# A change to a kernel

A Trainium2 kernel in raw Bass. Each change is traced through the code before it is run; then its result is given, and at the end why.

## The inputs

The reference program's inputs, by name, type and shape:

~~~text
x: float32 [16, 256, 256]
ctx_1024: float32 [16, 256, 256]
mask_BxSxS2_bf0: bool [16, 256, 256]
mask_SxS_ik1: int32 [256, 256]
L0_xattn_Wq: float32 [256, 1024]
L0_xattn_bq: float32 [1024]
L0_xattn_Wk: float32 [256, 1024]
L0_xattn_bk: float32 [1024]
L0_xattn_Wv: float32 [256, 1024]
L0_xattn_bv: float32 [1024]
L0_xattn_Wo: float32 [1024, 256]
L0_xattn_bo: float32 [256]
L0_xattn_gamma: float32 [256]
L0_xattn_beta: float32 [256]
L1_xattn_q_w: float32 [256, 256]
L1_xattn_q_b: float32 [256]
L1_xattn_k_w: float32 [256, 256]
L1_xattn_k_b: float32 [256]
L1_xattn_v_w: float32 [256, 256]
L1_xattn_v_b: float32 [256]
L1_xattn_o_w: float32 [256, 256]
L1_xattn_o_b: float32 [256]
L1_xattn_cq_w: float32 [256, 256]
L1_xattn_cq_b: float32 [256]
L1_xattn_ck_w: float32 [256, 256]
L1_xattn_ck_b: float32 [256]
L1_xattn_cv_w: float32 [256, 256]
L1_xattn_cv_b: float32 [256]
L1_xattn_co_w: float32 [256, 256]
L1_xattn_co_b: float32 [256]
L1_xattn_lin1_w: float32 [256, 1024]
L1_xattn_lin1_b: float32 [1024]
L1_xattn_lin2_w: float32 [1024, 256]
L1_xattn_lin2_b: float32 [256]
L1_xattn_ln1_g: float32 [256]
L1_xattn_ln1_b: float32 [256]
L1_xattn_ln2_g: float32 [256]
L1_xattn_ln2_b: float32 [256]
L1_xattn_ln3_g: float32 [256]
L1_xattn_ln3_b: float32 [256]
~~~

## The kernel

This version passes the check below. Parts that the changes do not touch are left out, as marked.

~~~python
from contextlib import ExitStack
import numpy as np
import concourse.bass as bass
from concourse import mybir
ALU = mybir.AluOpType
ACT = mybir.ActivationFunctionType
AXIS = mybir.AxisListType
F32 = mybir.dt.float32
F32R = mybir.dt.float32r
BF16 = mybir.dt.bfloat16
I32 = mybir.dt.int32
U8 = mybir.dt.uint8
P = 128
BATCH, TOK, D = 16, 256, 256
TT, DT = TOK // P, D // P
HEADS = 16
PAIRS, QUADS = HEADS // 2, HEADS // 4
DH0, DH1 = 64, D // HEADS
INNER = HEADS * DH0
FF = 1024
SLOT = 32
HALF = 64
# ... lines 23 to 30 stand in the diff
STREAM = {**dict.fromkeys(("columns", "mask_in"), "x"),
          **dict.fromkeys(("A", "q", "k", "v", "kc", "vc", "wo", "mask", "ln0", "x_in", "res0", "save_c"), "a"),
          **dict.fromkeys(("B", "x1T", "ks", "qs", "vs", "os", "res1"), "b"),
          **dict.fromkeys(("C", "ln1", "x2T", "qc", "res2", "value_c"), "c"),
          **dict.fromkeys(("oc", "ln2", "x3T", "h", "hd", "y", "ln3", "res3", "store"), "m")}
LN_STEPS = {"ln0": 1, "ln1": 1, "ln2": 1, "ln3": 3}
NEXT = {"a": "b", "b": "c", "c": "m"}
LAST = {"a": 1, "b": 2, "b2": 1, "c": 3, "c2": 2, "c3": 1, "m": 4, "m2": 3, "m3": 2, "m4": 1}
HOME = {"c3": "B"}
class Line:
# ... lines 41 to 47 left out
    def advance(self, jobs):
        g, pairs, steps = self.places, self.pairs, self.steps
        if g - 1 in pairs:
            steps.append(("R",) + pairs[g - 1])
        if g - BLOCKS in pairs:
            steps.append(("D",) + pairs[g - BLOCKS])
        steps.extend(jobs)
        old = pairs.get(g - LAG - 1)
        quad = old and old[1] % 2 and (old[0], old[1] // 2, old[2])
        if quad:
            steps.append(("W",) + quad)
        if g in pairs:
            steps.append(("X",) + pairs[g])
        if quad:
            steps.append(("AV",) + quad)
        self.places += 1
def schedule(present, carried):
    def step(kind, name, i=0, stream=None):
        return kind, name, i, stream or STREAM[name]
    job = lambda name, i=0, stream=None: step("J", name, i, stream)
    half = lambda name: step("H", name)
    ln = lambda name: step("LN", name)
    res = lambda name, i: step("N", name, i)
    dma = lambda what, s: ("DMA", what, s, STREAM[s])
    io = lambda name: step("IO", name)
# ... lines 73 to 75 left out
    order = [(name, 2 * q + j) for name, q in
             zip("AAABCBACBBCC", (0, 1, 2, 0, 0, 1, 3, 1, 2, 3, 2, 3)) for j in range(2)]
    first = [job("q", 0, "x"), job("k", 0, "x"), job("q", 1, "x"), job("k", 1, "x")]
    wo = [half("wo"), job("wo"), ln("ln0")]
    os = [job("os")]
    closed = "c" in present
# ... lines 82 to 115 stand in the diff
    steps += here(head)
    line = Line(steps, carried)
    for o in order:
        if STREAM[o[0]] in present:
            line.score(*step("S", *o)[1:])
            line.advance(here(after[o]))
# ... lines 122 to 129 stand in the diff
    steps = []
    job = lambda stream, name, i=0: ("J", name, i, stream)
    half = lambda stream, name: ("H", name, 0, stream)
    ln = lambda stream, name: ("LN", name, 0, stream)
    res = lambda stream, name, i: ("N", name, i, stream)
    dma = lambda stream, what, s: ("DMA", what, s, stream)
    io = lambda stream, name: ("IO", name, 0, stream)
# ... lines 137 to 195 stand in the diff
            if stream == "c3" and p == 0:
# ... lines 197 to 204 stand in the diff
              io("m3", "store"), job("m4", "h", 0), job("m4", "hd"), res("m4", "res3", 0), res("m4", "res3", 1),
              job("m4", "h", 1), job("m4", "h", 2), half("m4", "y"), job("m4", "y"), ln("m4", "ln3"), io("m4", "store")]
    return steps
class Body:
    def __init__(self, batches, before=None, base=None):
        self.batches = {s: n for s, n in batches.items() if n is not None}
        self.before = before
        self.base = base or (before.end if before else (0, 0))
        self.present = set(self.batches)
# ... lines 214 to 224 left out
    def place(self, step):
        _, name, p, stream = step
        if ("S", name, p, stream) in self.pairs:
            return self.base[0] + self.pairs.index(("S", name, p, stream))
        return self.base[0] - len(self.before.pairs) + self.before.pairs.index(("S", name, p, STREAM[name]))
    def quad(self, step):
        return self.place(step) // 2
    def pair_at(self, place):
        i = place - self.base[0]
        body = self if i >= 0 else self.before
        pair = body.pairs[i]
        return pair, body.batch(pair)
    def slot(self, step, ring):
        return self.place(step) % ring
# ... lines 239 to 251 left out
def program(nc, io):
    with ExitStack() as ctx:
        def sb(name, shape, dt=F32):
            return ctx.enter_context(nc.sbuf_tensor(name, shape, dt))
        def sem(name):
            return ctx.enter_context(nc.semaphore(name))
        wq0, wk0, wv0 = (sb(n, [P, DT, INNER]) for n in ("wq0", "wk0", "wv0"))
        wo0 = sb("wo0", [P, INNER // P, D])
        w1 = {n: sb("w_" + n, [P, DT, D]) for n in ("q", "k", "v", "o", "cq", "ck", "cv", "co")}
# ... lines 261 to 266 left out
        row = {n: sb("row_" + n, [P, D]) for n in
# ... lines 268 to 271 left out
        own = sb("own", [P, 2])
        mask_u8 = sb("mask_u8", [P, TT, TOK], U8)
        mask_a = sb("mask_a", [P, TT, TOK], BF16)
        mask_b = sb("mask_b", [P, TT, TOK], BF16)
        x_t, c_t = sb("x_t", [P, DT, TOK]), sb("c_t", [P, DT, TOK])
        q0 = sb("q0", [P, PAIRS // 2, TOK])
# ... lines 278 to 288 stand in the diff
        v_next = sb("v_next", [P, TT, D])
        ctx1 = {s: sb("ctx1_" + s, [P, DT, TOK]) for s in "BC"}
        res = {n: sb("res_" + n, [P, TT, D]) for n in ("ln0", "ln1", "ln2", "ln3")}
        x1_t, x2_t, x3_t = sb("x1_t", [P, DT, TOK]), sb("x2_t", [P, DT, TOK]), sb("x3_t", [P, DT, TOK])
        lns = ("ln0", "ln1", "ln2", "ln3")
        stats = {s: sb("stats_" + s, [P, TT, 6]) for s in lns}
# ... lines 295 to 303 left out
        two = lambda t: t[:, :].rearrange("p (a n) -> p a n", a=2)
        w_in = {n: sem("w_in_" + n) for n in ("bias0", "bias_v", "bo0", "out0", "attn1", "mlp", "small", "mask")}
        w_in0 = {n: [sem(f"w_in_{n}0_{i}") for i in range(4)] for n in "qkv"}
        x_in, m_in = sem("x_in"), sem("m_in")
        x_cols_in, c_cols_in = sem("x_cols_in"), sem("c_cols_in")
        out_done = sem("out_done")
# ... lines 310 to 316 stand in the diff
        pool_step = sem("pool_step")
        att = "ABC"
        small = len(col) - 3 + 2 + len(row) - 1 + 3
        SAVES, PARTS, SPREADS = 4, 4, 8
        scored = {s: sem("scored_" + s) for s in att}
        masked = {s: sem("masked_" + s) for s in att}
        exped = {s: sem("exped_" + s) for s in att}
        recipd = {s: sem("recipd_" + s) for s in att}
        normed = {s: sem("normed_" + s) for s in att}
        flipped = sem("flipped")
        landed = [sem(f"landed{i}") for i in range(T_RING)]
        weighed = {s: sem("weighed_" + s) for s in att}
        ctx_out = {s: sem("ctx_out_" + s) for s in att}
        filled = {n: sem("filled_" + n) for n in {**DVE_JOBS, **ACT_JOBS}}
        taken = {n: sem("taken_" + n) for n in {**DVE_JOBS, **ACT_JOBS}}
        q_high = {s: sem("q_high_" + s) for s in "BC"}
        k_high = {s: sem("k_high_" + s) for s in "BC"}
        k_saved = sem("k_saved")
        spread_k = {s: sem("spread_k_" + s) for s in "BC"}
        spread_q = {s: sem("spread_q_" + s) for s in "BC"}
        v_saved, v_loaded = sem("v_saved"), sem("v_loaded")
        k_parts = nc.dram_tensor("k_parts", (BATCH, 2, PARTS, DH1, PAIRS, TOK), F32)
        v_kept = nc.dram_tensor("v_kept", (BATCH, P, TT, D), F32)
        ln_dve = {n: sem("dve_" + n) for n in lns}
        ln_out = {n: sem("out_" + n) for n in lns}
        ln_rstd = {n: sem("rstd_" + n) for n in lns}
        res_ready = {n: sem("ready_" + n) for n in lns}
# ... lines 344 to 350 left out
        def count(b, per, n):
            return b * per + n
# ... lines 353 to 358 left out
        BIAS1 = {"qs": "q", "qc": "cq", "ks": "k", "kc": "ck"}
        def place(p):
            return 4 * (p // 4) + 2 * (p % 2) + (p // 2) % 2
        def score_bank(body, step, i):
            return ps_s[(2 * body.place(step) + i) % 4]
# ... lines 364 to 374 left out
        def _(sp):
            def load_mask(body, step):
# ... lines 377 to 380 left out
                sp.dma_start(mask_u8[:, :, :].unsqueeze(1), m_d[:, bass.ds(b, 1)]).then_inc(m_in, 16)
            def load_residual(body, step):
                b = body.batch(step)
                sp.wait_ge(taken["x1T"], count(b - 1, 1, 1))
                sp.wait_ge(res_ready["ln1"], count(b - 1, 2, 2))
                sp.dma_start(res["ln0"][:, :, :].unsqueeze(1), x_d[:, bass.ds(b, 1)]).then_inc(x_in, 16)
            def load_columns(body, step):
# ... lines 388 to 391 left out
                sp.dma_start(x_t[:, :, :].unsqueeze(1), x_cols[:, bass.ds(b, 1)]).then_inc(x_cols_in, 16)
                for n in ("k", "v", "kc", "vc"):
                    sp.wait_ge(filled[n], count(b - 1, jobs_of(n), jobs_of(n)))
                sp.dma_start(c_t[:, :, :].unsqueeze(1), c_cols[:, bass.ds(b, 1)]).then_inc(c_cols_in, 16)
            def store(body, step):
                b = body.batch(step)
                sp.wait_ge(ln_out["ln3"], count(b, 3, 3))
                sp.dma_start(o_d[:, bass.ds(b, 1)], res["ln3"][:, :, :].unsqueeze(1)).then_inc(out_done, 16)
            def save_cross(body, step):
                b = body.batch(step)
                sp.wait_ge(taken["kc"], count(b, 1, 1))
                for part in range(PARTS):
                    sp.dma_start(k_parts[bass.ds(b, 1), :, part].rearrange("b e r c t -> (r c) b e t"),
                                 k_hl[:, part % 2].unsqueeze(1)).then_inc(k_saved, 16)
                sp.wait_ge(taken["vc"], count(b, 1, 1))
                sp.dma_start(v_kept[bass.ds(b, 1)].rearrange("b p t d -> p b t d"),
                             v_next[:, :, :].unsqueeze(1)).then_inc(v_saved, 16)
            def load_values(body, step):
                b = body.batch(step)
                sp.wait_ge(v_saved, count(b, 16, 16))
                home = HOME.get(step[3], "C")
                if home == "B":
                    sp.wait_ge(weighed["B"], count(b, QUADS, QUADS))
                elif not (isinstance(b, int) and b == 0):
                    sp.wait_ge(weighed["C"], count(b - 1, QUADS, QUADS))
                sp.dma_start(v1[home][:, :, :].unsqueeze(1),
                             v_kept[bass.ds(b, 1)].rearrange("b p t d -> p b t d")).then_inc(v_loaded, 16)
            def home_free(s, b, home):
                if s != home:
                    sp.wait_ge(scored["B"], count(b, HEADS, HEADS))
                elif not (isinstance(b, int) and b == 0):
                    sp.wait_ge(scored[s], count(b - 1, HEADS, HEADS))
            def spread_keys(b):
                sp.wait_ge(taken["ks"], count(b, 1, 1))
                home_free("B", b, "B")
# ... lines 427 to 441 stand in the diff
                for part in range(PARTS):
                    if part % 2 == 0:
                        sp.wait_ge((q_high[s], taken["qs" if s == "B" else "qc"])[part // 2], count(b, 1, 1))
                    for e in range(2):
                        row = HALF * e + DH1 * part
# ... lines 447 to 460 stand in the diff
                cols = slice(i * D, (i + 1) * D)
                for w, n in ((wq0, "q"), (wk0, "k"), (wv0, "v")):
                    sp.dma_start(w[:, :, cols], wide(L0 + "W" + n)[:, :, cols]).then_inc(w_in0[n][i], 16)
                    if i == 0 and n == "q":
                        sp.dma_start(mask_u8[:, :, :], m_d[:, 0]).then_inc(m_in, 16)
                if i == 0:
                    sp.dma_start(res["ln0"][:, :, :], x_d[:, 0]).then_inc(x_in, 16)
                    sp.dma_start(row["bo0"][:, :], io[L0 + "bo"].partition_broadcast(P)).then_inc(w_in["bo0"], 16)
            sp.dma_start(h_t[:, 0:TT, :].bitcast(I32), io["mask_SxS_ik1"].rearrange("(t p) k -> p t k", p=P)
                         ).then_inc(w_in["mask"], 16)
# ... lines 471 to 476 left out
            for n in w1:
                if n in ("o", "co"):
                    by_rows = io[f"{L1}{n}_w"].rearrange("(e g q) n -> e q g n", e=2, q=HALF)
                    for e in range(2):
                        sp.dma_start(w1[n][HALF * e:HALF * (e + 1), :, :], by_rows[e]).then_inc(w_in["attn1"], 16)
                else:
                    sp.dma_start(unsorted.get(n, w1[n])[:, :, :], wide(f"{L1}{n}_w")).then_inc(w_in["attn1"], 16)
# ... lines 484 to 489 left out
            for n in sorted_bias:
                sp.wait_ge(bias_sorted, 16 * DT * len(sorted_bias))
# ... lines 492 to 498 left out
            for n, src in (("g0", L0 + "gamma"), ("b0", L0 + "beta"),
                           ("g1", L1 + "ln1_g"),
                           ("b1", L1 + "ln1_b"), ("g2", L1 + "ln2_g"), ("b2", L1 + "ln2_b"),
                           ("g3", L1 + "ln3_g"), ("b3", L1 + "ln3_b")):
                sp.dma_start(row[n][:, :], io[src].partition_broadcast(P)).then_inc(w_in["small"], 16)
            for n, src in (("o", L1 + "o_b"), ("co", L1 + "co_b"), ("l2", L1 + "lin2_b")):
                sp.dma_start(landing[n], io[src].partition_broadcast(P)).then_inc(w_in["small"], 16)
            sp.dma_start(wl1[:, :, :], wide(L1 + "lin1_w")).then_inc(w_in["mlp"], 16)
# ... lines 507 to 513 stand in the diff
                    elif step[0] == "DMA":
                        what, s, b = step[1], step[2], body.batch(step)
                        home = HOME.get(step[3], s)
                        if what == "q":
                            spread_queries(s, b, home)
# ... lines 519 to 524 left out
        def _(pe):
# ... lines 526 to 530 left out
            def product(out, lhs, rhs):
                n = len(lhs)
                for i in range(n):
                    last = nc.tensor.matmul(out, lhs[i], rhs[i], start=i == 0, stop=i == n - 1)
                return last
            def transposes(ps, src):
                for d in range(DT):
                    for t in range(TT):
                        last = nc.tensor.transpose(ps[:, d, t * P:(t + 1) * P],
                                                   src[:, t, d * P:(d + 1) * P], ident[:, :])
                return last
            def columns_out(ps, w, first, src):
                for m in range(2):
                    c = (first + m) * P
# ... lines 545 to 550 stand in the diff
                    last = product(ps[:, t, :], [src[:, d, t * P:(t + 1) * P] for d in range(n)],
                                   [w[:, d, :] for d in range(n)])
                return last
            def first_half(body, step):
                _, name, _, _ = step
                b = body.batch(step)
                ps = two(bank_of(body, step))
                wait_bank_free(body, ("J",) + step[1:])
                if name == "wo":
                    pe.wait_ge(ctx_out["A"], count(b, QUADS, QUADS))
# ... lines 561 to 563 left out
                else:
                    pe.wait_ge(taken["h"], count(b, 3, 3))
                    pe.wait_ge(taken["hd"], count(b, 1, 1))
                    tokens_out(ps, h_t, wl2, [0])
            def job(body, step):
                _, name, i, _ = step
# ... lines 570 to 572 left out
                first = isinstance(b, int) and b == 0
                ps = two(bank_of(body, step))
                if name not in ("wo", "y"):
                    wait_bank_free(body, step)
                if name in ("q", "k"):
# ... lines 578 to 584 stand in the diff
                        pe.wait_ge(w_in0["v"][i], 16)
                    last = tokens_out(ps, c_t, wv0[:, :, i * D:(i + 1) * D])
# ... lines 587 to 593 stand in the diff
                    last = tokens_out(ps, c_t, w1["cv"])
                elif name == "wo":
                    last = tokens_out(ps, k0_ctx, wo0, [1])
                elif name in ("x1T", "x2T", "x3T"):
                    ln = "ln" + str(int(name[1]) - 1)
                    pe.wait_ge(ln_out[ln], count(b, 1, 1))
# ... lines 600 to 606 stand in the diff
                elif name == "vs":
                    pe.wait_ge(taken["x1T"], count(b, 1, 1))
                    last = tokens_out(ps, x1_t, w1["v"])
                elif name in ("os", "oc"):
                    s = "B" if name == "os" else "C"
                    pe.wait_ge(ctx_out[s], count(b, QUADS, QUADS))
                    last = tokens_out(ps, ctx1[s], w1["o" if name == "os" else "co"])
                elif name in ("h", "hd"):
                    pe.wait_ge(taken["x3T"], count(b, 1, 1))
# ... lines 616 to 621 left out
            def scores(body, step):
                _, s, p, _ = step
                b = body.batch(step)
                if s == "A":
                    pe.wait_ge(taken["q"], count(b, 4, p // 2 + 1))
# ... lines 627 to 647 stand in the diff
                        last = nc.tensor.matmul(two(score_bank(body, step, e))[:, t, :], q[r, t * P:(t + 1) * P], k[r],
                                                start=True, stop=True)
                        if t == TT - 1:
                            last.then_inc(scored[s], 1)
# ... lines 652 to 662 stand in the diff
                if s == "A":
                    pe.wait_ge(taken["v"], count(b, 4, quad + 1))
                elif s == "B":
                    pe.wait_ge(taken["vs"], count(b, 1, 1))
                else:
                    pe.wait_ge(v_loaded, count(b, 16, 16))
                past = body.earlier(step, 1, lambda x: x[0] == "W")
                if past:
                    (_, s0, quad0, _), b0 = past
                    pe.wait_ge(ctx_out[s0], count(b0, QUADS, quad0 + 1))
# ... lines 673 to 694 left out
        def _(act):
# ... lines 696 to 699 left out
            def job(body, step):
                _, name, i, _ = step
                if name not in ACT_JOBS:
                    return
                b = body.batch(step)
                ps = two(bank_of(body, step))
                act.wait_ge(filled[name], count(b, jobs_of(name), i + 1))
                if name == "v":
                    nc.scalar.activation(v0[:, :, i % 2 * D:(i % 2 + 1) * D], ps, ACT.Copy).then_inc(taken[name], 1)
                    return
                if name == "vc":
                    if not (isinstance(b, int) and b == 0):
                        act.wait_ge(v_saved, count(b - 1, 16, 16))
                    nc.scalar.activation(v_next[:, :, :], ps, ACT.Copy).then_inc(taken[name], 1)
                    return
                if name in ("x1T", "x2T", "x3T"):
                    n = str(int(name[1]) - 1)
                    out = {"x1T": x1_t, "x2T": x2_t, "x3T": x3_t}[name]
                    for d in range(DT):
                        last = nc.scalar.activation(out[:, d, :], ps[:, d, :], ACT.Identity,
                                                    bias=col["b" + n][:, d:d + 1],
                                                    scale=col["g" + n][:, d:d + 1])
                    last.then_inc(taken[name], 1)
                    return
                out, bias = (k0_ctx, col["bk0"]) if name == "k" else (h_t, col["l1"])
                for m in range(2):
                    c = 2 * i + m
                    last = nc.scalar.activation(out[:, c, :], ps[:, m, :],
                                                ACT.Relu if name == "h" else ACT.Identity,
                                                bias=bias[:, c:c + 1])
                last.then_inc(taken[name], 1)
            def exps(body, step):
# ... lines 732 to 741 stand in the diff
                    last.then_inc(exped[s], 1)
            def evac_weighed(body, step):
                _, s, quad, _ = step
                b = body.batch(step)
                if s == "A":
                    act.wait_ge(weighed[s], count(b, QUADS, quad + 1))
# ... lines 748 to 754 left out
                elif quad % 2 == 0:
                    act.wait_ge(weighed[s], count(b, QUADS, quad + 1))
# ... lines 757 to 768 left out
        def _(dve):
# ... lines 770 to 772 left out
            dve.wait_ge(out_done, 16)
            nc.vector.memset(mv["ln0"][:, :, :], 0.0).then_inc(dve_const, 1)
            dve.wait_ge(ident_ready, 1)
            for f in range(2):
                last = nc.vector.tensor_reduce(
# ... lines 778 to 787 stand in the diff
                for n, bias in (("b0", "o"), ("b1", "co"), ("b2", "l2")):
                    last = nc.vector.tensor_tensor(row[n][:, :], row[n][:, :], landing[bias], ALU.add)
                last.then_inc(dve_const, 1)
                dve.wait_ge(w_in["mask"], 16)
                nc.vector.tensor_scalar(mask_b[:, :, :], h_t[:, 0:TT, :].bitcast(I32), 0.0, -BIG,
# ... lines 793 to 795 left out
            def held(value):
                return value if isinstance(value, int) else dve.to_reg(value)
            def job(body, step):
                _, name, i, _ = step
                if name == "mask":
                    b = body.batch(step)
                    dve.wait_ge(m_in, count(b, 16, 16))
                    nc.vector.tensor_scalar(mask_a[:, :, :], mask_u8[:, :, :], 0.0, -BIG,
                                            ALU.not_equal, ALU.mult).then_inc(mask_read, 1)
                if name not in DVE_JOBS:
                    return
                b = body.batch(step)
                ps = two(bank_of(body, step))
                dve.wait_ge(filled[name], count(b, jobs_of(name), i + 1))
                if name == "q":
                    bias = col["bq0"][:, 2 * i:2 * i + 2].unsqueeze(2).to_broadcast([P, DT, TOK])
                    nc.vector.tensor_tensor(q0[:, 2 * (i % 2):2 * (i % 2) + 2, :], ps, bias, ALU.add
                                            ).then_inc(taken[name], 1)
                elif name == "vs":
                    nc.vector.tensor_copy(v1["B"][:, :, :], ps).then_inc(taken[name], 1)
                elif name in BIAS1:
                    split(body, step, ps)
                elif name == "hd":
                    for m in range(2):
                        c = FF // P - 2 + m
                        last = nc.vector.tensor_scalar(h_t[:, c, :], ps[:, m, :], col["l1"][:, c:c + 1],
                                                       0.0, ALU.add, ALU.max)
                    last.then_inc(taken[name], 1)
                else:
                    residual(name, b, ps)
            def split(body, step, ps):
# ... lines 827 to 835 left out
                if past:
# ... lines 837 to 839 left out
                    dve.wait_ge(saved, count(b0, n, n))
# ... lines 841 to 849 left out
            def residual(name, b, ps):
# ... lines 851 to 854 left out
                nc.vector.tensor_tensor(y[:, :, :], ps, y[:, :, :], ALU.add).then_inc(taken[name], 1)
# ... lines 856 to 859 left out
                value = held(count(b, 2, 1))
                dve.wait_ge(dve_const, 1)
                dve.wait_ge(ln_dve[ln], value)
# ... lines 863 to 881 left out
            def extremes(body, step):
                _, s, p, _ = step
                b = body.batch(step)
                slot = body.slot(step, P_RING)
                n = body.place(step)
                if n >= P_RING:
# ... lines 888 to 903 stand in the diff
            def reciprocals(body, step):
                _, s, p, _ = step
                slot = body.slot(step, P_RING)
                dve.wait_ge(exped[s], count(body.batch(step), HEADS, 2 * p + 2))
# ... lines 908 to 919 stand in the diff
                if s == "A" or quad % 2 == 0:
                    return
                b = body.batch(step)
                o = quad // 2
                dve.wait_ge(weighed[s], count(b, QUADS, quad + 1))
                dve.wait_ge(ctx_out[s], count(b, QUADS, quad))
# ... lines 926 to 935 left out
        def _(pool):
# ... lines 937 to 942 left out
            def sort_weights():
                pool.wait_ge(w_in["attn1"], 16 * (len(w1) + 2))
# ... lines 945 to 951 left out
            def job(body, step):
                _, name, i, _ = step
                if body.present == {"x", "a"} and (name, i) == ("k", 3):
                    sort_weights()
                if name not in LN_AFTER:
                    return
                ln = LN_AFTER[name]
                b = body.batch(step)
                pool.wait_ge(ln_dve[ln], count(b, 2, 2))
                nc.gpsimd.tensor_tensor(var_eps[ln][:, :], mv[ln][:, :, 1], eps[:, :],
                                        ALU.add).then_inc(ln_rstd[ln], 1)
                pool.wait_ge(ln_rstd[ln], count(b, 2, 1))
                nc.gpsimd.tensor_tensor(rstd[ln][:, :], var_eps[ln][:, :], minus_half[:, :],
                                        ALU.pow).then_inc(ln_rstd[ln], 1)
            def next_residual(body, step):
                _, name, half, _ = step
# ... lines 968 to 982 left out
                if n == 0:
                    pool.wait_ge(x_in, count(b, 16, 16))
# ... lines 985 to 989 left out
            def normalize(body, step):
                _, s, p, _ = step
                slot = body.slot(step, P_RING)
                pool.wait_ge(recipd[s], count(body.batch(step), PAIRS, p + 1))
                for e in range(2):
                    rows = prob[:, slot, e]
                    nc.gpsimd.tensor_tensor(rows, rows, recip[:, slot, e].unsqueeze(2)
                                            .to_broadcast([P, TT, TOK]), ALU.mult).then_inc(normed[s], 1)
# ... lines 998 to 1004 left out
_OUT = (BATCH, TOK, D)
def kernel(**inputs):
    import concourse.bacc as bacc
    from concourse.bass_utils import run_bass_kernel_spmd
    nc = bacc.Bacc("TRN2", target_bir_lowering=False, num_devices=1, dynamic_dma_scratch_size=1024)
# ... lines 1010 to 1015 stand in the diff
    program(nc, io)
    return run_bass_kernel_spmd(nc, [arrays], core_ids=[0]).results[0]["out"]
~~~

## The check

Each version is built for the chip and then run in the instruction-level simulator with its race detector on. The run must end, and the outputs must be finite and agree with the reference within bounds. A version can fail by a data race, a semaphore race, a deadlock, NaN or inf, wrong values, a read of memory that it has not written, or a refusal by the build. The simulator fills memory that was never written with NaN and refuses most reads of bytes that still belong to an earlier tile. The race detector takes semaphore waits and drains, with what follows from them, as order. Queue order serves between TensorE's matmuls and transposes, except in the row-tile case below; on another engine it does not order a compute instruction's write after an earlier compute instruction's read, whatever the distance. It also counts as data races, when nothing orders them, two engines on one PSUM bank and 32-partition quadrant, reads included; two matmuls from different row tiles of one tiling mode into one bank and quadrant; and two Pool instructions in which different Q7 cores both read or both write the same 16 partitions, the cores being counted from each operand's start partition. A wait on an engine's compute instruction covers its earlier compute instructions. Most reads of SBUF or PSUM bytes last written under another tensor's name are refused, padding included.

## Change 1, to the kernel above

~~~diff
--- before.py
+++ after.py
@@ -23,8 +23,8 @@
 EPS = 1e-5
 BIG = 2.0 ** 127
 SCALE = {"A": DH0 ** -0.5, "B": DH1 ** -0.5, "C": DH1 ** -0.5}
-P_RING, B_RING, T_RING = 3, 2, 4
-LAG, BLOCKS = 3, 2
+P_RING, B_RING, T_RING = 3, 2, 2
+LAG, BLOCKS = 4, 2
 DVE_JOBS = {"q": 4, "kc": 1, "wo": 1,
             "qs": 1, "ks": 1, "vs": 1, "os": 1, "qc": 1, "oc": 1, "hd": 1, "y": 1}
 ACT_JOBS = {"k": 4, "v": 4, "vc": 1, "x1T": 1, "x2T": 1, "x3T": 1, "h": 3}
@@ -82,34 +82,35 @@
     late = [job("os", 0, "c")] * bool(carried)
     head = [dma("k", "C"), job("x1T"), job("mask")]
     after = {
-        ("A", 0): late + [dma("k", "B"), job("ks"), dma("q", "B")],
-        ("A", 1): [job("qs"), ln("ln1"), job("v", 0)],
-        ("A", 2): [job("x2T"), job("q", 2), job("qc"), io("value_c")],
-        ("A", 3): [job("k", 2), dma("q", "C"), job("v", 1)],
-        ("A", 4): [job("oc"), job("vs")],
-        ("A", 5): [ln("ln2")],
-        ("B", 0): [job("x3T"), job("v", 2)],
-        ("B", 1): [res("res3", 0), res("res3", 1), job("h", 0)],
-        ("C", 0): [job("hd")],
-        ("C", 1): [job("h", 1), job("q", 3), res("res2", 0), res("res2", 1)],
-        ("B", 2): [],
+        ("A", 0): [job("ks")],
+        ("A", 1): late + [job("qs"), dma("k", "B")],
+        ("A", 2): [job("v", 0), ln("ln1"), job("q", 2), dma("q", "B")],
+        ("A", 3): [job("x2T"), job("k", 2), job("v", 1)],
+        ("A", 4): [job("qc"), job("vs")],
+        ("A", 5): [job("oc"), dma("q", "C")],
+        ("B", 0): [ln("ln2"), io("value_c")],
+        ("B", 1): [job("x3T"), job("v", 2), res("res3", 0), res("res3", 1)],
+        ("C", 0): [job("h", 0)],
+        ("C", 1): [job("hd"), job("q", 3), res("res2", 0), res("res2", 1)],
+        ("B", 2): [job("h", 1)],
         ("B", 3): [res("res1", 0), job("k", 3), job("h", 2)],
         ("A", 6): [half("y"), res("res1", 1)],
-        ("A", 7): [io("x_in")],
-        ("C", 2): [job("y")],
-        ("C", 3): [io("mask_in"), job("kc"), res("res0", 0)],
-        ("B", 4): [job("v", 3), io("save_c"), io("store"), job("vc")],
-        ("B", 5): [io("columns"), ln("ln3")],
-        ("B", 6): [half("wo")] * closed,
-        ("B", 7): [job("wo")] * closed,
-        ("C", 4): [job("k", 0, "x")] * closed,
-        ("C", 5): [job("q", 0, "x")] * closed,
-        ("C", 6): [job("q", 1, "x"), ln("ln0")] * closed,
+        ("A", 7): [],
+        ("C", 2): [job("y"), io("x_in")],
+        ("C", 3): [io("mask_in"), job("kc")],
+        ("B", 4): [job("v", 3), job("vc"), res("res0", 0)],
+        ("B", 5): [io("columns"), io("save_c"), ln("ln3")],
+        ("B", 6): [],
+        ("B", 7): [half("wo")] * closed + [io("store")],
+        ("C", 4): [job("wo")] * closed,
+        ("C", 5): [job("k", 0, "x")] * closed,
+        ("C", 6): [job("q", 0, "x"), job("q", 1, "x"), ln("ln0")] * closed,
         ("C", 7): [job("k", 1, "x")] * closed,
     }
     if present == {"x", "a"}:
-        after = {place: [x for x in jobs if x[1:3] not in (("res0", 0), ("x_in", 0), ("mask_in", 0))] for place, jobs in after.items()}
+        after = {place: [x for x in jobs if x[1:3] not in (("res0", 0), ("x_in", 0), ("mask_in", 0), ("v", 2), ("v", 3))] for place, jobs in after.items()}
         after["A", 0] = [job("k", 1)] + after["A", 0]
+        after["A", 7] = [job("v", 2)]
         head += [res("res0", 0), io("mask_in")]
     if present == {"x"}:
         first = first[:3]
@@ -122,8 +123,8 @@
         else:
             steps += here(after[o])
     if not closed:
-        for _ in range(LAG + 1):
-            line.advance([])
+        for i in range(LAG + 1):
+            line.advance([job("v", 3)] if present == {"x", "a"} and i == 1 else [])
         steps += here(wo + os + first)
     return steps
 def last_schedule(carried):
@@ -137,59 +138,59 @@
     steps += [dma("c", "k", "C"), job("b", "x1T"), job("a", "mask")]
     places = [
         ("A", "a", [
-            [job("c", "os"), job("b", "ks"), dma("b", "k", "B"), ln("c", "ln1")],
-            [job("b", "qs"), dma("b", "q", "B")],
-            [job("c", "x2T"), job("c", "qc"), dma("c", "q", "C"), job("a", "v", 0)],
-            [job("a", "k", 2), job("a", "q", 2)],
-            [job("m", "oc"), job("b", "vs")],
-            [io("c", "value_c"), ln("m", "ln2"), job("a", "k", 3), job("a", "q", 3)],
-            [job("m", "x3T"), job("a", "v", 1), job("a", "v", 2), res("m", "res3", 0)],
-            [job("m", "h", 0), res("m", "res3", 1)]]),
+            [job("b", "ks")],
+            [job("c", "os"), job("b", "qs"), dma("b", "k", "B")],
+            [dma("b", "q", "B"), ln("c", "ln1"), job("a", "v", 0), job("a", "q", 2)],
+            [job("c", "x2T"), job("a", "k", 2)],
+            [job("c", "qc"), job("b", "vs")],
+            [job("m", "oc"), dma("c", "q", "C"), job("a", "k", 3), job("a", "q", 3)],
+            [io("c", "value_c"), ln("m", "ln2"), job("a", "v", 1)],
+            [job("m", "x3T"), job("a", "v", 2), res("m", "res3", 0), res("m", "res3", 1)]]),
         ("B", "b", [
-            [job("a", "v", 3), res("c", "res2", 0)],
-            [job("m", "h", 1), res("c", "res2", 1)],
+            [job("m", "h", 0), res("c", "res2", 0)],
+            [job("a", "v", 3), job("m", "h", 1), res("c", "res2", 1)],
             [job("a", "kc"), res("b", "res1", 0)],
-            [job("m", "hd"), res("b", "res1", 1), io("a", "x_in")],
+            [job("m", "hd"), res("b", "res1", 1)],
+            [job("a", "vc"), io("a", "x_in")],
             [res("a", "res0", 0), half("a", "wo"), job("a", "wo")],
-            [ln("a", "ln0"), job("a", "vc")],
-            [io("a", "save_c"), job("b2", "x1T"), job("m", "h", 2)],
-            [job("b2", "ks"), job("b2", "qs")]]),
+            [io("a", "save_c"), ln("a", "ln0"), job("m", "h", 2)],
+            [job("b2", "x1T")]]),
         ("C", "c", [
-            [dma("b2", "k", "B"), dma("b2", "q", "B")],
-            [half("m", "y")],
-            [job("m", "y")],
+            [half("m", "y"), job("b2", "ks")],
+            [job("b2", "qs"), dma("b2", "k", "B")],
+            [job("m", "y"), dma("b2", "q", "B")],
             [],
-            [job("b", "os"), job("b2", "vs")],
-            [ln("c2", "ln1"), ln("m", "ln3")],
-            [io("m", "store"), job("c2", "x2T")],
-            [job("c2", "qc"), dma("c2", "k", "C")]]),
+            [],
+            [job("b", "os"), job("b2", "vs"), ln("m", "ln3")],
+            [ln("c2", "ln1"), io("m", "store")],
+            [job("c2", "x2T"), dma("c2", "k", "C")]]),
         ("B", "b2", [
+            [job("c2", "qc")],
             [dma("c2", "q", "C")],
             [],
             [],
             [],
             [job("m2", "oc"), io("c2", "value_c")],
             [ln("m2", "ln2")],
-            [job("m2", "x3T"), res("m2", "res3", 0)],
-            [dma("c3", "k", "C"), res("m2", "res3", 1), res("c2", "res2", 0)]]),
+            [job("m2", "x3T"), res("m2", "res3", 0), res("m2", "res3", 1)]]),
         ("C", "c2", [
+            [job("m2", "h", 0), dma("c3", "k", "C"), res("c2", "res2", 0)],
             [res("c2", "res2", 1)],
             [job("m2", "hd"), res("b2", "res1", 0)],
             [res("b2", "res1", 1)],
-            [job("m2", "h", 0)],
+            [job("m2", "h", 1)],
             [job("b2", "os")],
             [ln("c3", "ln1")],
-            [job("c3", "x2T"), job("c3", "qc"), io("c3", "value_c")],
-            [dma("c3", "q", "C"), job("m2", "h", 1)]]),
+            [job("c3", "x2T"), job("c3", "qc"), dma("c3", "q", "C"), io("c3", "value_c")]]),
         ("C", "c3", [
             [],
             [],
             [ln("m2", "ln3")],
             [io("m2", "store")],
+            [],
             [job("m3", "oc")],
             [ln("m3", "ln2")],
-            [job("m3", "x3T"), res("m3", "res3", 0)],
-            [job("m3", "h", 0), res("m3", "res3", 1)]])]
+            [job("m3", "x3T"), res("m3", "res3", 0), res("m3", "res3", 1)]])]
     line = Line(steps, carried)
     for name, stream, jobs in places:
         for p in range(PAIRS):
@@ -197,8 +198,9 @@
                 steps += [job("m2", "h", 2), half("m2", "y"), job("m2", "y")]
             line.score(name, p, stream)
             line.advance(jobs[p])
-    line.advance([job("m3", "h", 1), res("c3", "res2", 0)])
-    line.advance([job("m3", "h", 2), res("c3", "res2", 1)])
+    line.advance([job("m3", "h", 0), res("c3", "res2", 0)])
+    line.advance([job("m3", "h", 1), res("c3", "res2", 1)])
+    line.advance([job("m3", "h", 2)])
     line.advance([job("m3", "hd")])
     line.advance([])
     steps += [job("m4", "oc"), half("m3", "y"), ln("m4", "ln2"), job("m3", "y"), job("m4", "x3T"), ln("m3", "ln3"),
@@ -278,11 +280,11 @@
         k0_ctx = sb("k0_ctx", [P, PAIRS, TOK])
         v0 = sb("v0", [P, TT, INNER // 2])
         prob = sb("prob", [P, P_RING, 2, TT, TOK])
-        blocks = sb("blocks", [P, B_RING, 4, 2 * TT * TT * SLOT])
-        prob_b = sb("prob_b", [P, T_RING, 4, 2 * TT * TT * SLOT])
+        blocks = sb("blocks", [P, B_RING, 4, 2, 2 * TT * TT * SLOT])
+        prob_b = sb("prob_b", [P, T_RING, 4, 2, 2 * TT * TT * SLOT])
         ext, sums, recip = (sb(n, [P, P_RING, 2, TT]) for n in ("ext", "sums", "recip"))
         k_hl, q_hl = sb("k_hl", [P, 2, DT, TOK]), sb("q_hl", [P, 2, DT, TOK])
-        k4 = {s: sb("k4_" + s, [P, 2, PAIRS, TOK], F32R) for s in "BC"}
+        k4 = {s: sb("k4_" + s, [P, PAIRS, TOK], F32R) for s in "BC"}
         q4 = {s: sb("q4_" + s, [P, PAIRS, TOK], F32R) for s in "BC"}
         h_t = sb("h_t", [P, FF // P, TOK])
         v1 = {s: sb("v1_" + s, [P, TT, D]) for s in "BC"}
@@ -310,7 +312,6 @@
         ident_ready = sem("ident_ready")
         dve_const = sem("dve_const")
         own_ready = sem("own_ready")
-        halves_cleared = sem("halves_cleared")
         w_sorted, bias_sorted = sem("w_sorted"), sem("bias_sorted")
         mask_read = sem("mask_read")
         mask_b_ready = sem("mask_b_ready")
@@ -427,15 +428,13 @@
                 for part in range(PARTS):
                     for e in range(2):
                         row = HALF * e + DH1 * part
-                        sp.dma_start(k4["B"][row:row + DH1, e].bitcast(F32), k_hl[:, part % 2, e]
+                        sp.dma_start(k4["B"][row:row + DH1].bitcast(F32), k_hl[:, part % 2, e]
                                      ).then_inc(spread_k["B"], 16)
             def load_keys(b, home):
                 sp.wait_ge(k_saved, count(b, 16 * SAVES, 16 * SAVES))
                 home_free("C", b, home)
-                for e in range(2):
-                    sp.dma_start(k4[home][HALF * e:HALF * (e + 1), e].bitcast(F32),
-                                 k_parts[bass.ds(b, 1)].rearrange("b e a r c t -> e (b a r) c t")[e]
-                                 ).then_inc(spread_k["C"], 16)
+                sp.dma_start(k4[home][:, :, :].bitcast(F32),
+                             k_parts[bass.ds(b, 1)].rearrange("b e a r c t -> (b e a r) c t")).then_inc(spread_k["C"], 16)
             def spread_queries(s, b, home):
                 parts = q_hl if s == "B" else k_hl
                 home_free(s, b, home)
@@ -447,14 +446,15 @@
                         sp.dma_start(q4[home][row:row + DH1].bitcast(F32), parts[:, part // 2, e]
                                      ).then_inc(spread_q[s], 16)
             def exchange(body, step):
-                n = body.place(step)
-                sp.wait_ge(flipped, n + 1)
-                if n >= T_RING:
-                    (_, s0, p0, _), b0 = body.pair_at(n - T_RING)
+                quad = body.quad(step)
+                sp.wait_ge(flipped, 2 * quad + 2)
+                if quad >= T_RING:
+                    (_, s0, p0, _), b0 = body.pair_at(2 * (quad - T_RING))
                     sp.wait_ge(weighed[s0], count(b0, QUADS, p0 // 2 + 1))
                 for q in range(4):
-                    sp.dma_start(prob_b[:, n % T_RING, q, :], blocks[q * SLOT:(q + 1) * SLOT, n % B_RING]
-                                 ).then_inc(landed[n % T_RING], 16)
+                    sp.dma_start(prob_b[:, quad % T_RING, q].rearrange("p j x -> p (j x)"),
+                                 blocks[q * SLOT:(q + 1) * SLOT, quad % B_RING].rearrange("r g j x -> r g (j x)")
+                                 ).then_inc(landed[quad % T_RING], 64 // 4)
             sp.dma_start(x_t[:, :, :], x_cols[:, 0]).then_inc(x_cols_in, 16)
             sp.dma_start(c_t[:, :, :], c_cols[:, 0]).then_inc(c_cols_in, 16)
             for i in range(4):
@@ -507,7 +507,7 @@
             sp.dma_start(wl2[:, :, :], wide(L1 + "lin2_w")).then_inc(w_in["mlp"], 16)
             for body in bodies():
                 for step in body.steps:
-                    if step[0] == "D":
+                    if step[0] == "D" and step[2] % 2:
                         exchange(body, step)
                     elif step[0] == "IO":
                         {"mask_in": load_mask, "x_in": load_residual, "columns": load_columns, "store": store, "save_c": save_cross, "value_c": load_values}[step[1]](body, step)
@@ -545,6 +545,13 @@
                     last = product(ps[:, m, :], [w[:, d, c:c + P] for d in range(DT)],
                                    [src[:, d, :] for d in range(DT)])
                 return last
+            def keys_out(ps, w, first, src):
+                for m in range(2):
+                    c = (first + m) * P
+                    last = product(ps[:, m, :].rearrange("p (k g r) -> p k g r", k=TT, r=SLOT),
+                                   [w[:, d, c:c + P] for d in range(DT)],
+                                   [src[:, d, :].rearrange("p (k r g) -> p k g r", k=TT, r=SLOT) for d in range(DT)])
+                return last
             def tokens_out(ps, src, w, only=range(TT)):
                 n = src.shape[1]
                 for t in only:
@@ -578,7 +585,10 @@
                     pe.wait_ge(x_cols_in if name == "q" else c_cols_in, count(b, 16, 16))
                     if first:
                         pe.wait_ge(w_in0[name][i], 16)
-                    last = columns_out(ps, wq0 if name == "q" else wk0, 2 * i, x_t if name == "q" else c_t)
+                    if name == "q":
+                        last = columns_out(ps, wq0, 2 * i, x_t)
+                    else:
+                        last = keys_out(ps, wk0, 2 * i, c_t)
                 elif name == "v":
                     pe.wait_ge(c_cols_in, count(b, 16, 16))
                     if first:
@@ -587,7 +597,7 @@
                 elif name == "kc":
                     if first:
                         pe.wait_ge(w_sorted, len(unsorted))
-                    last = columns_out(ps, w1["ck"], 0, c_t)
+                    last = keys_out(ps, w1["ck"], 0, c_t)
                 elif name == "vc":
                     if first:
                         pe.wait_ge(w_in["attn1"], 16 * (len(w1) + 2))
@@ -600,7 +610,7 @@
                     last = transposes(ps, res[ln])
                 elif name in ("qs", "ks"):
                     pe.wait_ge(taken["x1T"], count(b, 1, 1))
-                    last = columns_out(ps, w1[BIAS1[name]], 0, x1_t)
+                    last = (keys_out if name == "ks" else columns_out)(ps, w1[BIAS1[name]], 0, x1_t)
                 elif name == "qc":
                     pe.wait_ge(taken["x2T"], count(b, 1, 1))
                     last = columns_out(ps, w1["cq"], 0, x2_t)
@@ -627,21 +637,15 @@
                     pe.wait_ge(taken["k"], count(b, 4, p // 2 + 1))
                     q, k = q0[:, p % 4, :], k0_ctx[:, p, :]
                 else:
-                    pe.wait_ge(halves_cleared, 1)
-                    n = 16 * SPREADS if s == "B" else 32
+                    n = 16 * SPREADS if s == "B" else 16
                     pe.wait_ge(spread_k[s], count(b, n, n))
                     pe.wait_ge(spread_q[s], count(b, 16 * SPREADS, 16 * SPREADS))
                     home = HOME.get(step[3], s)
-                    q, k = q4[home][:, place(p), :], k4[home][:, :, place(p), :]
+                    q, k = q4[home][:, place(p), :], k4[home][:, place(p), :]
                 past = body.earlier(step, 2, lambda x: x[0] == "S")
                 if past:
                     (_, s0, p0, _), b0 = past
                     pe.wait_ge(masked[s0], count(b0, HEADS, 2 * p0 + 2))
-                if s != "A":
-                    for t in range(TT):
-                        nc.tensor.matmul(two(score_bank(body, step, t)), q[:, t * P:(t + 1) * P], k,
-                                         start=True, stop=True).then_inc(scored[s], 1)
-                    return
                 for t in range(TT):
                     for e in range(2):
                         r = slice(HALF * e, HALF * (e + 1))
@@ -652,11 +656,10 @@
             def weigh(body, step):
                 _, s, quad, _ = step
                 b = body.batch(step)
-                first = body.place(("S", s, 2 * quad, step[3]))
-                for n in (first, first + 1):
-                    pe.wait_ge(landed[n % T_RING], 64 * (n // T_RING + 1))
-                by_query = [prob_b[:, n % T_RING].rearrange("p q (e t k r) -> p e k t q r", e=2, t=TT, k=TT)
-                            for n in (first, first + 1)]
+                n = body.quad(("S", s, 2 * quad, step[3]))
+                pe.wait_ge(landed[n % T_RING], 64 * (n // T_RING + 1))
+                by_query = [prob_b[:, n % T_RING, :, j].rearrange("p q (e t k r) -> p e k t q r", e=2, t=TT, k=TT)
+                            for j in range(2)]
                 def weighted(out, w, j, e, kt, **tile):
                     return nc.tensor.matmul(out.rearrange("p (t q r) -> p t q r", t=TT, r=SLOT), w,
                                             by_query[j][:, e, kt], start=kt == 0, stop=kt == TT - 1, **tile)
@@ -732,10 +735,9 @@
                 _, s, p, _ = step
                 b = body.batch(step)
                 slot = body.slot(step, P_RING)
-                for i in range(2):
-                    act.wait_ge(masked[s], count(b, HEADS, 2 * p + i + 1))
-                    for j in range(2):
-                        e, t = (i, j) if s == "A" else (j, i)
+                for e in range(2):
+                    act.wait_ge(masked[s], count(b, HEADS, 2 * p + e + 1))
+                    for t in range(TT):
                         tile = prob[:, slot, e, t, :]
                         last = nc.scalar.activation(tile, tile, ACT.Exp, bias=ext[:, slot, e, t:t + 1],
                                                     scale=-1.0, accum_out=sums[:, slot, e, t:t + 1])
@@ -778,10 +780,6 @@
                     own[:, f:f + 1], ident[:, :].rearrange("p (j f r) -> p f j r", f=2, r=DH1)[:, f],
                     AXIS.XY, ALU.add)
             last.then_inc(own_ready, 1)
-            for s in "BC":
-                for e in range(2):
-                    last = nc.vector.memset(k4[s][HALF * e:HALF * (e + 1), 1 - e].bitcast(F32), 0.0)
-            last.then_inc(halves_cleared, 1)
             dve.wait_ge(w_in["bias0"], 32)
             def constants_of_layer1():
                 dve.wait_ge(w_in["small"], 16 * small)
@@ -888,16 +886,15 @@
                     dve.wait_ge(flipped, n - P_RING + 1)
                 if s == "A" and p == 0:
                     dve.wait_ge(mask_read, count(b, 1, 1))
-                for i in range(2):
-                    value = held(count(b, HEADS, 2 * p + i + 1))
+                for e in range(2):
+                    value = held(count(b, HEADS, 2 * p + e + 1))
                     dve.wait_ge(dve_const, 1)
                     dve.wait_ge(scored[s], value)
-                    for j in range(2):
-                        e, t = (i, j) if s == "A" else (j, i)
+                    for t in range(TT):
                         mask = {"A": mask_a[:, t, :], "B": mask_b[:, t, :],
                                 "C": zero[:, :].to_broadcast([P, TOK])}[s]
                         last = nc.vector.tensor_tensor_reduce(
-                            out=prob[:, slot, e, t, :], in0=two(score_bank(body, step, i))[:, j, :], in1=mask,
+                            out=prob[:, slot, e, t, :], in0=two(score_bank(body, step, e))[:, t, :], in1=mask,
                             scale=-SCALE[s], scalar=BIG, op0=ALU.add, op1=ALU.min,
                             accum_out=ext[:, slot, e, t:t + 1])
                     last.then_inc(masked[s], 1)
@@ -908,12 +905,12 @@
                 nc.vector.reciprocal(recip[:, slot], sums[:, slot]).then_inc(recipd[s], 1)
             def turn_blocks(body, step):
                 _, s, p, _ = step
-                n = body.place(step)
+                quad = body.quad(step)
                 dve.wait_ge(normed[s], count(body.batch(step), HEADS, 2 * p + 2))
-                if n >= B_RING:
-                    dve.wait_ge(landed[(n - B_RING) % T_RING], 64 * ((n - B_RING) // T_RING + 1))
-                src = prob[:, body.slot(step, P_RING)].rearrange("p e t (k r g) -> p (e t k) g r", k=TT, r=SLOT)
-                out = blocks[:, n % B_RING].rearrange("p g (m q) -> p m g q", q=SLOT)
+                if quad >= B_RING and p % 2 == 0:
+                    dve.wait_ge(landed[(quad - B_RING) % T_RING], 64 * ((quad - B_RING) // T_RING + 1))
+                src = prob[:, body.slot(step, P_RING)].rearrange("p e t (k g r) -> p (e t k) g r", k=TT, r=SLOT)
+                out = blocks[:, quad % B_RING, :, p % 2].rearrange("p g (m q) -> p m g q", q=SLOT)
                 nc.vector.transpose(out, src).then_inc(flipped, 1)
             def evac_weighed(body, step):
                 _, s, quad, _ = step
@@ -1010,6 +1007,9 @@
     arrays = {n: np.ascontiguousarray(a) for n, a in inputs.items() if n != "ctx_1024"}
     for n, a in (("x_cols", inputs["x"]), ("ctx_cols", inputs["ctx_1024"])):
         arrays[n] = np.ascontiguousarray(np.swapaxes(np.asarray(a), 1, 2))
+    for n in ("mask_BxSxS2_bf0", "mask_SxS_ik1"):
+        a = arrays[n].reshape(*arrays[n].shape[:-1], TT, SLOT, P // SLOT)
+        arrays[n] = np.ascontiguousarray(np.swapaxes(a, -1, -2)).reshape(arrays[n].shape)
     io = {n: nc.dram_tensor(n, a.shape, mybir.dt.from_np(a.dtype), kind="ExternalInput").ap()
           for n, a in arrays.items()}
     io["out"] = nc.dram_tensor("out", _OUT, F32, kind="ExternalOutput").ap()
~~~

### Trace

1. Hunks in order.
- Constants: `T_RING` 4 to 2, `LAG` 3 to 4.
- `schedule`, `last_schedule`: jobs, LN steps and DMAs move to other places. The flush runs `LAG + 1` advances, and `v` 2 and 3 are re-placed when only x and a are present.
- SBUF: `blocks` and `prob_b` gain a pair index j; `k4` loses its half index. `halves_cleared` is removed.
- SP: `spread_keys` and `load_keys` write the smaller `k4`; `exchange` works per quad.
- PE: `keys_out` permutes key columns. B/C scores take the path of A. `weigh` reads by quad.
- ACT/DVE: (e, t) loops become uniform, the `k4` memset goes, and `turn_blocks` indexes by quad.
- Host: the last axis of both masks is permuted.

2. Space. `blocks` goes from 2·4·256·4 = 8 KiB to 16 KiB per partition. `prob_b` stays at 16 KiB. The two `k4` go from 16 to 8 KiB each. The net is 8 KiB less.

3. Is the key order consistent? `keys_out` writes column k·128+g·32+r from token k·128+4r+g. The host swap of (TT, 32, 4) to (TT, 4, 32) puts the same token in the same mask column. `turn_blocks` now reads `(k g r) -> g r`, so block g, row r is token 4r+g. `exchange` maps source (r, g) of [32,4,512] onto destination partition 4r+g of [128,512]. Row p of `prob_b` is therefore token p, the order of V. All three key producers (`k`, `ks`, `kc`) use `keys_out`, so no key matrix remains in the old order.

4. New access patterns. The moving operand is [P,2,4,32] with steps 128, 1, 4; the output is contiguous, 256 fp32 in one half bank. Both have one partition dim and three free dims. The transpose source has steps 128, 32, 1 and its output, `p m g q`, has 32, 512, 1, in whole 32×32 blocks. `by_query` keeps p, t, q, r, with the q step now 512. Shapes agree.

5. `k4` without cleared halves: does anything read unwritten rows? B is written for rows 64e+16·part+0..15, with e in 0..1 and part in 0..3: all 128. C's single DMA covers `(b e a r)` = 1·2·4·16 = 128 rows, one increment of 16, and the wait is now `n = ... else 16`. The scores read `k[r]` with r of 64 rows, and q likewise. The zeros are no longer needed.

6. The score banks: could two row tiles meet in one bank? The path writes `score_bank(body, step, e)`, bank (2·place+e) % 4. Even banks get rows 0–63 and odd banks rows 64–127, always. Reuse waits `masked` for the pair two earlier. Each e increments `scored` once at t = 1, so 2 per pair and 16 per batch, and the DVE reads bank e after 2p+e+1. The ACT loop matches that numbering.

7. Removed waits: `halves_cleared` stood only before B/C scores in the printed code and ordered the memset. The memset is gone with it. `own_ready` keeps its increment on the reduce.

8. `exchange`, first trips. Quad 0 waits `flipped` ≥ 2 and sends four DMAs of 16, so `landed[0]` = 64. Quad 1 uses `landed[1]`. Quad 2 waits for `weighed` of quad 0, then takes `landed[0]` to 128. `weigh` waits 64·(n//2+1): 64, 64, 128. An increment for quad n+2 cannot enter before n was weighed, so each target has one meaning. `turn_blocks` for quad 2 waits for `landed[0]` ≥ 64 at even p; odd p follows on the same DVE after that wait. The write into `blocks` is thus ordered after the DMA reads.

9. Can these rings cycle? The exchange of quad q is emitted at place 2q+3, W of quad q−2 at 2q+2, and W of q at 2q+6. The turn of quad q+2 (place 2q+6) needs the exchange from 2q+3. Every wait points backwards. Pairs of a quad are adjacent in `order`, and 24 places make 12 quads, even.

10. Steady places: A0–5 at 0–5, B0–1 at 6–7, C0–1 at 8–9, B2–3 at 10–11, A6–7 at 12–13, C2–3 at 14–15, B4–7 at 16–19, C4–7 at 20–23. The W of B's last quad falls at 24, A0 of the next body; `os` is at A1. C's falls at 28; `oc` is at A5 (29). A's falls at 18; `wo`'s half is at 19. Jobs precede W inside one place, so each needs the later place, and has it.

11. `v0` holds two quads. W of A0 is at 6 and `v` 2 at 7; W of A1 is at 8 and `v` 3 at 16; readers are at 10 and 18. With x and a only, `v` 2 is after place 6 and `v` 3 at place 9, after W at 8 and before W of quad 3 at 12. ACT's wait on `filled` covers the earlier PE read.

12. Last schedule. `v` 2 is at 7 and `v` 3 at 9, after W at 6 and 8. B ends at 15, so W is at 20 and `os`, `vs` at 21. C ends at 23, W is at 28, and the third list has `oc` as its sixth entry, place 29. For b2, W is at 36 and `os` at 37. For c2, W is at 44 and `oc` at 45. Each list has eight entries, and five advances close it. c3 keys go home to B after `scored["B"]`, all emitted by 31; its values follow `weighed["B"]` at 36.

13. `k_hl` users alternate: `ks` then its spread, `qc` then its spread, `kc` then `save_c`. In the last schedule `save_c` is at 14 and b2's `ks` at 16. `split` waits on `saved`; which DMA it names is partly left out.

14. One new pattern: `half("m", "y"), job("b2", "ks")`, then `qs`, then `y`. Elsewhere no J step lies between a half and its job. Would `wait_bank_free` for y, taken at the half, name `ks`, which is behind it on PE? With two job banks it would, and PE would stop. With three, y follows b2's `x1T`, already issued. `bank_of` and `wait_bank_free` are left out. Four banks hold scores, and `weigh` waits for the W just before it (`earlier(step, 1, ...)`), which suits a single weigh buffer. One [P,2,256] fp32 buffer is one bank, which would leave three of eight. That is an inference, so the place stays open but unproven.

15. Forecast: data layout, counts and ring distances close on printed lines. The riskiest new access is the turn into `blocks` over a DMA source, closed by `dve.wait_ge(landed[(quad - B_RING) % T_RING], ...)`. The residual risk is a deadlock at step 14. A pass is expected.

Verdict before the run: it passes the check (chance of passing: 72 in 100).

### Result

The version passed the check.

## Why change 1 passed

A near version failed with a data race:

~~~text
RaceCondition: Single-core race (core 0)
WRITE(v0) without proper synchronization with prior op READ(v0) which is PE instruction #97, but this WRITE is only synchronized with PE instructions through #92.
Prior Instruction I-2362 :  PE Matmult wait:S[ctx_out_A]>=1 out=[dt.float32@ps_av_set:[[512, 64], [1, 256]]] in=[dt.float32@prob_b_set+2048:[[4096, 128], [64, 2], [512, 4], [1, 32]], dt.float32@v0_set+256:[[1024, 128], [1, 64]]] start_tensor_calc=True stop_tensor_calc=False tile_size=(128, 64) tile_position=(0, 0) 
[cut]
~~~

From that version to this one:

~~~diff
--- before.py
+++ after.py
@@ -109,6 +109,7 @@
     }
     if present == {"x", "a"}:
-        after = {place: [x for x in jobs if x[1:3] not in (("res0", 0), ("x_in", 0), ("mask_in", 0))] for place, jobs in after.items()}
+        after = {place: [x for x in jobs if x[1:3] not in (("res0", 0), ("x_in", 0), ("mask_in", 0), ("v", 2), ("v", 3))] for place, jobs in after.items()}
         after["A", 0] = [job("k", 1)] + after["A", 0]
+        after["A", 7] = [job("v", 2)]
         head += [res("res0", 0), io("mask_in")]
     if present == {"x"}:
@@ -123,6 +124,6 @@
             steps += here(after[o])
     if not closed:
-        for _ in range(LAG + 1):
-            line.advance([])
+        for i in range(LAG + 1):
+            line.advance([job("v", 3)] if present == {"x", "a"} and i == 1 else [])
         steps += here(wo + os + first)
     return steps
~~~

`v0` has two slots, and ACT writes `v0[:, :, i % 2 * D:(i % 2 + 1) * D]` after `act.wait_ge(filled[name], ...)`. In the `v` branch no other printed wait stands, so that wait orders a reuse only if PE issued the old AV before the `v` job.

With `LAG` 4, the AV of A quad 0 falls at place 6 and of quad 1 at place 8; with 3 they fell at 5 and 7. In the body with only x and a, jobs listed under absent streams' pairs are emitted without advancing the line. The dictionary alone puts `v` 2 between A5 and A6, before place 6, and `v` 3 after A7, before the flush begins at place 8. The passing version uses `after["A", 7] = [job("v", 2)]` and `[job("v", 3)]` at `i == 1`: places 7 and 9, ahead of their users at 10 and 12.

The near run's read is `v0_set+256` with `prob_b_set+2048`: slot 1 of both, under `ctx_out_A>=1`, hence A quad 1. The write reached PE only through #92, short of #97; it is likely `v` 3. The `v` 2 overwrite of slot 0 is not named there. The deciding rule, that a wait on an engine's compute instruction covers its earlier compute instructions and not later ones, comes from the check and the message.

On a chip. No chip run of this version is shown, and a pass in the simulator leaves that open.

The trace in hindsight. The forecast was right. Step 11 decided it: reads at 6 and 8, refills at 7 and 9 in the x-and-a body, and 7 and 16 in the steady body, all recount.

Step 12 is false in "the third list has `oc` as its sixth entry": that list is the fourth, `("B", "b2", ...)`; its places 24 to 31 still give 29.

Step 14 rested on the left-out `bank_of` and `wait_bank_free`, and guessed three job banks; the result settles that no deadlock occurred in this run. Steps 9 and 13 also lean on left-out lines, the calls of `turn_blocks` and the body of `split`. Step 15 named the `blocks` turn as riskiest, while the near run failed on `v0`.

To carry over. When a lag in a software pipeline grows, recount each ring refill against the delayed last read in every body, the partly filled early ones included, where jobs listed under absent streams' pairs are emitted without advancing the line.
